# A change to a kernel

A Trainium2 kernel in Tile for eight cores. Each change is traced through the code before it is run; then its result is given, and at the end why.

## The inputs

From the reference program:

~~~python
kernel_name = 'mk_conv_preact_d2_conv_nhwc128_db3f7d'
~~~

The reference program's inputs, by name, type and shape, before any split over the cores:

~~~text
x: bfloat16 [64, 56, 56, 128]
L0_conv_qkv_w: bfloat16 [128, 384]
L0_conv_qkv_b: bfloat16 [384]
L0_conv_proj_w: bfloat16 [128, 128]
L0_conv_proj_b: bfloat16 [128]
L1_conv_qkv_w: bfloat16 [128, 384]
L1_conv_qkv_b: bfloat16 [384]
L1_conv_proj_w: bfloat16 [128, 128]
L1_conv_proj_b: bfloat16 [128]
L1_conv_bias_table: bfloat16 [169, 4]
~~~

## The kernel

This version passes the check below.

~~~python
import numpy as np
import ml_dtypes
import concourse.bass as bass
from concourse import mybir
from concourse.kernels.custom_comms.operand import get_peer_info
from concourse.libnrt import ArmIdentity
F32 = mybir.dt.float32
BF16 = mybir.dt.bfloat16
ALU = mybir.AluOpType
ACTF = mybir.ActivationFunctionType
ET = mybir.EngineType
NIMG = 8
HW = 56
PIT = 60
EPS = 1e-5
SCALES = (128.0 ** -0.5, 32.0 ** -0.5)
def input_shard_spec():
    return {"x": (("core_a", "core_b", "hbm"), None, None, None)}
def fv(base, off, dims):
    return bass.AP(base.tensor, base.offset + off, [base.ap[0], *dims])
def _patch_cols(fn):
    m = np.zeros((64, 49), np.float32)
    for k in range(49):
        for q in range(49):
            m[k, q] = fn(k // 7, k % 7, q // 7, q % 7)
    return m
def _masks():
    right = _patch_cols(lambda r, c, a, b: 0.0 if (c < 4) == (b < 4) else -1e9)
    bottom = _patch_cols(lambda r, c, a, b: 0.0 if (r < 4) == (a < 4) else -1e9)
    corner = np.minimum(right, bottom)
    edge = np.concatenate([np.zeros((64, 49), np.float32), right], 0)
    low = np.zeros((128, 4, 49), np.float32)
    for p in range(4):
        low[:64, p] = bottom
        low[64:, p] = corner if p == 3 else bottom
    return np.concatenate([edge, low.reshape(128, 196)], 1)
def kernel(tc, ins, outs):
    nc = tc.nc
    x, out = ins["x"], outs[0]
    ident_np = np.eye(128, dtype=np.float32)
    grp = np.kron(np.eye(32, dtype=np.float32), np.ones((4, 4), np.float32))
    kmask = np.zeros((64, 1), np.float32)
    kmask[:49] = 1.0
    kmask = np.concatenate([kmask, kmask], 0)
    ident_d = nc.inline_tensor(ident_np.astype(ml_dtypes.bfloat16), name="c_ident")
    flip_np = np.zeros((49, 128), np.float32)
    for k in range(49):
        flip_np[48 - k, k] = flip_np[48 - k, 64 + k] = 1.0
    flip_d = nc.inline_tensor(flip_np.astype(ml_dtypes.bfloat16), name="c_flip")
    mask_d = nc.inline_tensor(_masks().astype(ml_dtypes.bfloat16), name="c_mask")
    f32_d = nc.inline_tensor(np.concatenate([grp, kmask], 1), name="c_f32")
    landing = nc.dram_tensor("landing", [8, NIMG, 112, 3584], BF16)
    tabd = nc.dram_tensor("tabd", [4, 169], BF16)
    tabx = nc.dram_tensor("tabx", [7, 364], BF16)
    pa_of = {}
    for k in range(128):
        a = ArmIdentity(k, n=128)
        pa_of[a.logical] = a.pa
    import contextlib
    with contextlib.ExitStack() as es:
        const = es.enter_context(tc.sbuf_pool(name="const", bufs=1))
        big = es.enter_context(tc.sbuf_pool(name="big", bufs=2))
        rowp = es.enter_context(tc.sbuf_pool(name="rowp", bufs=3))
        small = es.enter_context(tc.sbuf_pool(name="small", bufs=4))
        psS = es.enter_context(tc.psum_pool(name="psS", bufs=2))
        psG = es.enter_context(tc.psum_pool(name="psG", bufs=6))
        def load_x(i):
            t = big.tile([112, 4, 896], BF16, name="xt")
            nc.sync.dma_start(
                out=t[:],
                in_=x[i].flatten().rearrange("(b p f) -> p b f", p=112, f=896),
            )
            return t
        x_first = load_x(0)
        ident = const.tile([128, 128], BF16, name="ident")
        nc.scalar.dma_start(out=ident[:], in_=ident_d[:, :])
        f32c = const.tile([128, 129], F32, name="f32c")
        nc.scalar.dma_start(out=f32c[:], in_=f32_d[:, :])
        flip = const.tile([49, 128], BF16, name="flip")
        nc.scalar.dma_start(out=flip[:], in_=flip_d[:, :])
        gmat, kmsk = f32c[:, 0:128], f32c[:, 128:129]
        wqkv, wp, bqkv, pb = [], [], [], []
        for l in range(2):
            w = const.tile([128, 384], BF16, name=f"wqkv{l}")
            nc.scalar.dma_start(out=w[:], in_=ins[f"L{l}_conv_qkv_w"][:, :])
            wqkv.append(w)
            b = const.tile([128, 3], BF16, name=f"bqkv{l}")
            nc.scalar.dma_start(out=b[:], in_=ins[f"L{l}_conv_qkv_b"][:].rearrange("(t p) -> p t", p=128))
            bqkv.append(b)
            p = const.tile([128, 128], BF16, name=f"wp{l}")
            nc.scalar.dma_start(out=p[:], in_=ins[f"L{l}_conv_proj_w"][:, :])
            wp.append(p)
            b = const.tile([128, 1], BF16, name=f"pb{l}")
            nc.scalar.dma_start(out=b[:], in_=ins[f"L{l}_conv_proj_b"][:].rearrange("(p o) -> p o", o=1))
            pb.append(b)
        maskt = const.tile([128, 245], BF16, name="maskt")
        nc.scalar.dma_start(out=maskt[:], in_=mask_d[:, :])
        relb = const.tile([49, 4, 49], BF16, name="relb")
        tab4 = const.tile([4, 169], BF16, name="tab4")
        nc.sync.dma_start(out=tab4[:], in_=ins["L1_conv_bias_table"][:, :].rearrange("t h -> h t"))
        nc.sync.dma_start(out=tabd[:, :], in_=tab4[:])
        nc.sync.dma_start(
            out=bass.AP(tabx, 0, [[91, 4], [364, 7], [1, 91]]),
            in_=bass.AP(tabd, 0, [[169, 4], [13, 7], [1, 91]]),
        )
        for rk in range(7):
            nc.sync.dma_start(
                out=relb[rk * 7 : rk * 7 + 7].rearrange("p h (a b) -> p (h a) b", b=7),
                in_=bass.AP(tabx, rk * 364, [[1, 7], [13, 28], [1, 7]]),
            )
        ones = const.tile([128, 1], BF16, name="ones")
        nc.vector.memset(ones[:], 1.0)
        mhalf = const.tile([128, 1], F32, name="mhalf")
        nc.gpsimd.memset(mhalf[:], -0.5)
        bq = []
        for l in range(2):
            b = const.tile([128, 1], F32, name=f"bq{l}")
            nc.vector.tensor_copy(out=b[:], in_=bqkv[l][:, 0:1])
            bq.append(b)
        cl = []
        for l in range(2):
            pc = psG.tile([128, 512], F32, name="g")
            nc.tensor.matmul(pc[:, 0:1], wp[l][:], bqkv[l][:, 2:3], start=True, stop=True)
            c = const.tile([128, 1], F32, name=f"cl{l}")
            nc.vector.tensor_tensor(out=c[:], in0=pc[:, 0:1], in1=pb[l][:], op=ALU.add)
            cl.append(c)
        c01 = const.tile([128, 1], F32, name="c01")
        nc.vector.tensor_tensor(out=c01[:], in0=cl[0][:], in1=cl[1][:], op=ALU.add)
        NB = 6
        kbs, pts, vbds, at2s, qxs = [], [], [], [], []
        for j in range(NB):
            t = const.tile([128, 8, 64], BF16, name=f"kb{j}")
            nc.gpsimd.memset(t[:], 0.0)
            kbs.append(t)
            t = const.tile([128, 800], BF16, name=f"pt{j}")
            nc.gpsimd.memset(t[:, 784:800], 1.0)
            pts.append(t)
            t = const.tile([128, 4, 4, 2, 34], BF16, name=f"vbd{j}")
            nc.gpsimd.memset(t[:], 0.0)
            for ab in range(2):
                lo = ab * 64
                nc.gpsimd.tensor_copy(
                    out=t[lo : lo + 64, :, :, ab, 32].rearrange("p a b -> p (a b)"),
                    in_=kmsk[lo : lo + 64].to_broadcast([64, 16]),
                )
            vbds.append(t)
        for j in range(2):
            t = const.tile([128, 896], BF16, name=f"at2_{j}")
            nc.gpsimd.memset(t[:, 784:896], 0.0)
            at2s.append(t)
        for j in range(3):
            t = const.tile([128, 4, 784], BF16, name=f"qx{j}")
            nc.gpsimd.memset(t[:], 0.0)
            qxs.append(t)
        xn0s, xn1s, x1s = [], [], []
        for j in range(2):
            t = const.tile([128, 64, 64], BF16, name=f"xn0_{j}")
            nc.gpsimd.memset(t[:], 0.0)
            xn0s.append(t)
            t = const.tile([128, 64, 64], BF16, name=f"xn1_{j}")
            nc.gpsimd.memset(t[:], 0.0)
            xn1s.append(t)
        for j in range(4):
            t = const.tile([128, 3248], BF16, name=f"x1_{j}")
            nc.gpsimd.memset(t[:, 3136:3248], 0.0)
            x1s.append(t)
        def group_norm_coeffs(ab, count, shift):
            pg = psG.tile([128, 512], F32, name="g")
            nc.tensor.matmul(pg[:, 0:2], gmat, ab[:], start=True, stop=True)
            st = small.tile([128, 8], F32, name="st")
            nc.vector.tensor_scalar(out=st[:, 0:2], in0=pg[:, 0:2], scalar1=1.0 / count, scalar2=None, op0=ALU.mult)
            nc.vector.tensor_tensor(out=st[:, 2:3], in0=st[:, 0:1], in1=st[:, 0:1], op=ALU.mult)
            nc.vector.tensor_tensor(out=st[:, 3:4], in0=st[:, 1:2], in1=st[:, 2:3], op=ALU.subtract)
            nc.vector.tensor_scalar(out=st[:, 3:4], in0=st[:, 3:4], scalar1=0.0, scalar2=EPS, op0=ALU.max, op1=ALU.add)
            sc = small.tile([128, 2], F32, name="sc")
            nc.gpsimd.tensor_tensor(out=sc[:, 0:1], in0=st[:, 3:4], in1=mhalf[:], op=ALU.pow)
            if shift is not None:
                nc.vector.tensor_tensor(out=st[:, 4:5], in0=st[:, 0:1], in1=shift[:], op=ALU.add)
                mean = st[:, 4:5]
            else:
                mean = st[:, 0:1]
            nc.vector.scalar_tensor_tensor(
                out=sc[:, 1:2], in0=mean, scalar=-1.0, in1=sc[:, 0:1], op0=ALU.mult, op1=ALU.mult
            )
            return sc
        def norm(o, i_, sc):
            nc.gpsimd.tensor_scalar(
                out=o, in0=i_, scalar1=sc[:, 0:1], scalar2=sc[:, 1:2], op0=ALU.mult, op1=ALU.add
            )
        xTs, x0c, x1c, st0, ots, qps = {}, {}, {}, {}, {}, {}
        def prep0_block(i, b):
            xt = xts[i]
            if b == 0:
                xTs[i] = big.tile([128, 56, PIT], BF16, name="xT")
                st0[i] = psG.tile([128, 512], F32, name="g")
            xT, pgm = xTs[i], st0[i]
            pt = psG.tile([128, 7, 112], BF16, name="g")
            for c in range(7):
                xj = xt[:, b, c * 128 : (c + 1) * 128]
                first, last = (b == 0 and c == 0), (b == 3 and c == 6)
                nc.tensor.matmul(pgm[:, 0:128], xj, xj, start=first, stop=last, skip_group_check=True)
                nc.tensor.matmul(pgm[:, 128:129], xj, ones[:112], start=False, stop=last, skip_group_check=True)
                nc.tensor.transpose(pt[:, c, :], xj, ident[:112, :112])
            ys = slice(14 * b, 14 * b + 14)
            dst = xT[:, ys, 0:56].rearrange("p y (w c) -> p c y w", c=7)
            src = pt[:].rearrange("p c (y w) -> p c y w", w=8)
            wrap = xT[:, ys, 56:59].rearrange("p y c -> p c y")
            if b % 2 == 0:
                nc.scalar.copy(out=dst, in_=src)
                nc.scalar.copy(out=wrap, in_=src[:, 0:3, :, 0])
            else:
                nc.vector.tensor_copy(out=dst, in_=src)
                nc.vector.tensor_copy(out=wrap, in_=src[:, 0:3, :, 0])
        def prep0_stats(i):
            pgm = st0.pop(i)
            ab = small.tile([128, 2], F32, name="ab")
            junk = small.tile([128, 128], BF16, name="junk")
            nc.vector.scalar_tensor_tensor(
                out=junk[:], in0=pgm[:, 0:128], scalar=1.0, in1=ident[:], op0=ALU.mult, op1=ALU.mult,
                accum_out=ab[:, 1:2],
            )
            nc.vector.tensor_copy(out=ab[:, 0:1], in_=pgm[:, 128:129])
            st0["ab0", i] = ab
        def prep0_coeffs(i):
            x0c[i] = group_norm_coeffs(st0.pop(("ab0", i)), 4.0 * 3136, None)
        def prep1_coeffs(i):
            x1c[i] = group_norm_coeffs(st0.pop(("ab1", i)), 4.0, cl[1])
        def norm0(i, wr):
            xT, xn = xTs[i], xn0s[i % 2]
            for r0, n, y in ([(0, 7, 7 * wr + 3)] if wr < 7 else [(0, 4, 52), (4, 3, 0)]):
                norm(
                    xn[:, 8 * wr : 8 * wr + 8, 7 * r0 : 7 * (r0 + n)].rearrange("p w (r c) -> p w r c", c=7),
                    xT[:, y : y + n, 3:59].rearrange("p r (w c) -> p w r c", c=7), x0c[i],
                )
        def norm1(i, wr):
            xr = x1s[i % 4][:, 0:3136].rearrange("p (y x) -> p y x", x=HW)
            norm(
                xn1s[i % 2][:, 8 * wr : 8 * wr + 8, 0:49].rearrange("p w (r c) -> p w r c", c=7),
                xr[:, 7 * wr : 7 * wr + 7, :].rearrange("p r (w c) -> p w r c", c=7), x1c[i],
            )
        def prep1_stats(i):
            stats = st0.pop(("s", i))
            mv = small.tile([128, 2], F32, name="mv")
            nc.vector.bn_aggr(out=mv[:], in_=stats[:])
            ab = small.tile([128, 2], F32, name="ab")
            nc.vector.tensor_tensor(out=ab[:, 0:1], in0=mv[:, 0:1], in1=cl[1][:], op=ALU.subtract)
            nc.vector.tensor_tensor(out=ab[:, 1:2], in0=ab[:, 0:1], in1=ab[:, 0:1], op=ALU.mult)
            nc.vector.tensor_tensor(out=ab[:, 1:2], in0=ab[:, 1:2], in1=mv[:, 1:2], op=ALU.add)
            st0["ab1", i] = ab
        def on(k):
            return 0 <= k < len(stream)
        def stage_qkv(n):
            l, i, wr = stream[n]
            xn = (xn0s if l == 0 else xn1s)[i % 2]
            kb, vbd = kbs[n % NB], vbds[n % NB]
            rhs = xn[:, 8 * wr : 8 * wr + 8, 0:49]
            if n % 2 == 0:
                qps[n // 2] = rowp.tile([128, 784], BF16, name="q")
            q = qps[n // 2]
            pk = psG.tile([128, 512], F32, name="g")
            nc.tensor.matmul(pk[:, 0:392], wqkv[l][:, 128:256], rhs, start=True, stop=True)
            nc.scalar.copy(out=kb[:, :, 0:49], in_=pk[:, 0:392].rearrange("p (a b) -> p a b", a=8))
            pq = psG.tile([128, 512], F32, name="g")
            nc.tensor.matmul(pq[:, 0:392], wqkv[l][:, 0:128], rhs, start=True, stop=True)
            nc.vector.tensor_scalar(
                out=q[:, (n % 2) * 392 : (n % 2 + 1) * 392], in0=pq[:, 0:392], scalar1=bq[l][:],
                scalar2=SCALES[l], op0=ALU.add, op1=ALU.mult,
            )
            if n % 2 == 1:
                qx = qxs[(n // 2) % 3]
                for h in range(4):
                    hs = slice(32 * h, 32 * h + 32)
                    nc.sync.dma_start(out=qx[hs, h, :], in_=q[hs, :])
            pv = psG.tile([128, 512], F32, name="g")
            for p in range(4):
                w = 8 * wr + 2 * p
                lhsT = xn[:, w : w + 2, :].rearrange("p w k -> p (w k)")
                nc.tensor.matmul(pv[:, p * 128 : (p + 1) * 128], lhsT, wqkv[l][:, 256:384], start=True, stop=True)
            vc = rowp.tile([128, 16, 32], BF16, name="vc")
            nc.scalar.copy(out=vc[:].rearrange("p a b -> p (a b)"), in_=pv[:])
            for ab in range(2):
                lo = ab * 64
                nc.gpsimd.tensor_copy(
                    out=vbd[lo : lo + 64, :, :, ab, 0:32].rearrange("p a b d -> p (a b) d").bitcast(F32),
                    in_=vc[lo : lo + 64].bitcast(F32),
                )
        def score_bias(n, g):
            l, i, wr = stream[n]
            ps = psS.tile([128, 512], F32, name="S")
            biased = True
            if l == 1:
                nc.tensor.matmul(
                    ps[:, 0:392], flip[:],
                    relb[:].rearrange("p a b -> p (a b)").unsqueeze(1).to_broadcast([49, 2, 196]),
                    start=True, stop=False, skip_group_check=True,
                )
            elif wr == 7:
                m = maskt[:, 49 + 98 * g : 49 + 98 * g + 98].rearrange("p (a b) -> p a b", a=2)
                nc.tensor.matmul(
                    ps[:, 0:392], ident[:], m.unsqueeze(2).to_broadcast([128, 2, 4, 49]),
                    start=True, stop=False, skip_group_check=True,
                )
            elif g == 1:
                nc.tensor.matmul(
                    ps[:, 196:392], ident[:], maskt[:, 0:49].unsqueeze(1).to_broadcast([128, 4, 49]),
                    start=True, stop=False, skip_group_check=True,
                )
            else:
                biased = False
            return ps, biased
        def scores(n, g, ps, biased):
            kb, pt, qx = kbs[n % NB], pts[n % NB], qxs[(n // 2) % 3]
            qo = (n % 2) * 392
            for pp in range(2):
                for ab in range(2):
                    w = 4 * g + 2 * pp + ab
                    nc.tensor.matmul(
                        ps[64 * ab : 64 * ab + 64, pp * 196 : (pp + 1) * 196],
                        kb[:, w, :],
                        qx[:, :, qo + w * 49 : qo + w * 49 + 49],
                        start=not biased, stop=True, skip_group_check=True,
                    )
            nc.scalar.activation(out=pt[:, g * 392 : (g + 1) * 392], in_=ps[:, 0:392], func=ACTF.Exp)
        def av(n, pg):
            pt, vbd = pts[n % NB], vbds[n % NB]
            pa = psG.tile([128, 512], F32, name="g")
            for pp in range(2):
                p = 2 * pg + pp
                for h in range(4):
                    o = (p * 4 + h) * 49
                    nc.tensor.matmul(
                        pa[64 * pp : 64 * pp + 64, h * 68 : (h + 1) * 68],
                        pt[:, o : o + 64],
                        vbd[:, p, h].rearrange("p a b -> p (a b)"),
                        start=True, stop=True, skip_group_check=True,
                    )
            pav = pa[:, 0:272].rearrange("p (g d) -> p g d", d=34)
            rt = small.tile([128, 8], F32, name="rt")
            nc.vector.reciprocal(rt[:], pav[:, :, 32])
            an = rowp.tile([128, 2, 128], BF16, name=f"an{pg}")
            nc.vector.tensor_tensor(
                out=an[:].rearrange("p a (h d) -> p h a d", h=4),
                in0=pav[:, :, 0:32].rearrange("p (h a) d -> p h a d", a=2),
                in1=rt[:].rearrange("p (h a) -> p h a", a=2).unsqueeze(3).to_broadcast([128, 4, 2, 32]),
                op=ALU.mult,
            )
            return an
        def attend(n, m):
            sb = [score_bias(n, g) for g in range(2)] if on(n) else None
            ans = []
            for g in range(2):
                if on(n):
                    scores(n, g, *sb[g])
                if on(m):
                    ans.append(av(m, g))
            return ans
        def stage_transpose(n, ans):
            l, i, wr = stream[n]
            pT = psG.tile([128, 512], BF16, name="g")
            for pg in range(2):
                for ab in range(2):
                    o = pT[:, pg * 256 : pg * 256 + 256].rearrange("p (a b q) -> p a b q", a=2, b=2)[:, :, ab, :]
                    nc.tensor.transpose(o, ans[pg][:, ab, :], ident[:])
            if l == 0:
                dst = rowp.tile([128, 392], BF16, name="aT")
                d = dst[:]
            else:
                dst = at2s[(wr // 2) % 2]
                d = dst[:, (wr % 2) * 392 : (wr % 2 + 1) * 392]
            nc.scalar.copy(
                out=d.rearrange("p (r w c) -> p w r c", r=7, w=8),
                in_=pT[:].rearrange("p (w k) -> p w k", w=8)[:, :, 0:49].rearrange("p w (r c) -> p w r c", r=7),
            )
            return dst
        def stage_out0(n, aT):
            l, i, wr = stream[n]
            xT, x1 = xTs[i], x1s[i % 4]
            if wr == 0:
                st0["s", i] = small.tile([128, 8, 6], F32, name="stats")
            stats = st0["s", i]
            av = aT[:].rearrange("p (r x) -> p r x", x=56)
            pp = psG.tile([128, 512], F32, name="g")
            po = pp[:, 0:392].rearrange("p (r x) -> p r x", x=56)
            nc.tensor.matmul(po[:, :, 3:56], wp[0][:], av[:, :, 0:53], start=True, stop=True, skip_group_check=True)
            nc.tensor.matmul(po[:, :, 0:3], wp[0][:], av[:, :, 53:56], start=True, stop=True, skip_group_check=True)
            pieces = [(0, 7, 7 * wr + 3)] if wr < 7 else [(0, 4, 52), (4, 3, 0)]
            for a, n_, yy in pieces:
                nc.vector.scalar_tensor_tensor(
                    out=x1[:, yy * 56 : (yy + n_) * 56].rearrange("p (r x) -> p r x", x=56),
                    in0=po[:, a : a + n_, :], scalar=c01[:], in1=xT[:, yy : yy + n_, 0:56],
                    op0=ALU.add, op1=ALU.add,
                )
            ch = [wr] if 1 <= wr < 7 else ([7, 0] if wr == 7 else [])
            for c in ch:
                nc.vector.bn_stats(out=stats[:, c, :], in_=x1[:, c * 392 : (c + 1) * 392])
            if wr == 7:
                prep1_stats(i)
        def stage_out1(n, at):
            l, i, wr = stream[n]
            if wr == 0:
                ots[i] = big.tile([112, 4, 896], BF16, name="ot")
            if wr % 2 == 0:
                return
            b, ot, x1 = wr // 2, ots[i], x1s[i % 4]
            for c0, m in ((0, 4), (4, 3)):
                po = psG.tile([128, 512], F32, name="g")
                for c in range(c0, c0 + m):
                    o = po[:, (c - c0) * 128 : (c - c0 + 1) * 128]
                    lo = fv(at[:], c, [[7, 128]])
                    lx = fv(x1[:], b * 784 + c, [[7, 128]])
                    nc.tensor.matmul(o, lo, wp[1][:], start=True, stop=False, skip_group_check=True)
                    nc.tensor.matmul(o, lx, ident[:], start=False, stop=True, skip_group_check=True)
                d = ot[:, b, c0 * 128 : (c0 + m) * 128]
                if c0 == 0:
                    nc.vector.tensor_copy(out=d, in_=po[:112, 0 : m * 128])
                else:
                    nc.scalar.copy(out=d, in_=po[:112, 0 : m * 128])
        q0 = [(0, i, w) for i in range(NIMG) for w in range(8)]
        q1 = [(1, i, w) for i in range(NIMG) for w in range(8)]
        stream, pos = [], {}
        while q0 or q1:
            e = q1[0] if q1 else None
            ok = e is not None and len(stream) >= pos.get((0, e[1], 7), 1 << 30) + 12
            if ok and (not q0 or stream[-1][0] == 0):
                e = q1.pop(0)
            elif q0:
                e = q0.pop(0)
            else:
                e = q1.pop(0)
            pos[e] = len(stream)
            stream.append(e)
        pieces_at = {}
        def at(n, fn, *a):
            pieces_at.setdefault(max(n, -1), []).append((n, lambda: fn(*a)))
        xts = {0: x_first}
        def load(i):
            xts[i] = load_x(i)
        for i in range(NIMG):
            base = pos[0, i, 0]
            if i:
                at(base - 18, load, i)
            for b in range(4):
                at(base - 14 + 2 * b if i > 1 else (base - 9 + b if i else -1), prep0_block, i, b)
            at(base - 5 if i else -1, prep0_stats, i)
            at(base - 4 if i else -1, prep0_coeffs, i)
            at(pos[0, i, 7] + 9, prep1_coeffs, i)
            for w in range(8):
                at(pos[0, i, w] - 3, norm0, i, w)
                at(max(pos[1, i, w] - 3, pos[0, i, 7] + 9), norm1, i, w)
        chunks = [(i, 0, 4) for i in range(NIMG - 1)] + [(NIMG - 1, b, 1) for b in range(4)]
        with tc.collective(
            replica_groups=[list(range(8))], shared_outs=[landing[:, :, :, :]], sems=len(chunks)
        ) as cc:
            def lv(r, ch):
                i, b, n = ch
                return landing[r, i].rearrange("p f -> (p f)")[b * 112 * 896 : (b + n) * 112 * 896].rearrange(
                    "(p f) -> p f", p=112
                )
            def outv(r, ch):
                i, b, n = ch
                return out[r * NIMG + i].flatten()[b * 112 * 896 : (b + n) * 112 * 896].rearrange(
                    "(b p f) -> p b f", p=112, f=896
                )
            def exchange(k, ot, drain):
                for arm in tc.SwitchCoreId([ET.Pool, ET.SP]):
                    rank = arm.logical % 8
                    b0 = arm.logical - rank
                    if k is not None:
                        ch = chunks[k]
                        src = ot[:, ch[1] : ch[1] + ch[2], :]
                        if rank == 0:
                            nc.sync.dma_start(out=outv(0, ch), in_=src)
                        else:
                            pr = get_peer_info(arm.pa, pa_of[b0])
                            cc.remote_dma(
                                lv(rank, ch), src.rearrange("p b f -> p (b f)"), remote_sem=cc.sems[k],
                                pid=pr.peer_pid, routing_id=pr.peer_routing_id, dma_engine_mask=pr.peer_dma_mask,
                            )
                    if rank == 0:
                        if k == 0:
                            cc.wait_entry_barrier(synchronizes=[])
                        for kk in drain:
                            ch = chunks[kk]
                            inc = sum(
                                get_peer_info(pa_of[b0 + r], pa_of[b0]).peer_dma_mask.bit_count() for r in range(1, 8)
                            )
                            cc.wait_inc(cc.sems[kk], inc, acquire=[lv(r, ch) for r in range(1, 8)])
                            for r in range(1, 8):
                                nc.sync.dma_start(
                                    out=outv(r, ch),
                                    in_=lv(r, ch).rearrange("p (b f) -> p b f", f=896),
                                )
            LS = 3
            state = {}
            kc = 0
            es.enter_context(tc.manual_schedule(engines={ET.PE}))
            for n in range(-1, len(stream) + LS + 4):
                for m, piece in pieces_at.get(n, ()):
                    piece()
                if n < 0:
                    continue
                state[n - LS - 1] = attend(n - LS, n - LS - 1)
                if on(n):
                    stage_qkv(n)
                if on(n - LS - 2):
                    state[n - LS - 2] = stage_transpose(n - LS - 2, state[n - LS - 2])
                m = n - LS - 3
                if on(m):
                    l, i, wr = stream[m]
                    a = state.pop(m)
                    if l == 0:
                        stage_out0(m, a)
                    else:
                        stage_out1(m, a)
                        if i < NIMG - 1 and wr == 7:
                            exchange(kc, ots[i], [kc - 1] if kc else [])
                            kc += 1
                        elif i == NIMG - 1 and wr % 2 == 1:
                            exchange(kc, ots[i], [kc - 1])
                            kc += 1
            exchange(None, None, [kc - 1])
~~~

## The check

Each version is built for the chip and then run in the instruction-level simulator with its race detector on. The run must end, and the outputs must be finite and agree with the reference within bounds. A version can fail by a data race, a semaphore race, a deadlock, NaN or inf, wrong values, a read of memory that it has not written, or a refusal by the build. The simulator fills memory that was never written with NaN and refuses most reads of bytes that still belong to an earlier tile. Tile gives a tile its slot at its first write; tiles of one tag take their slots in the order in which the code first writes them, while other ready work may be reordered; a deadlock over slots is found when the kernel is built.

## Change 1, to the kernel above

~~~diff
--- before.py
+++ after.py
@@ -60,12 +60,13 @@
     with contextlib.ExitStack() as es:
         const = es.enter_context(tc.sbuf_pool(name="const", bufs=1))
         big = es.enter_context(tc.sbuf_pool(name="big", bufs=2))
+        big3 = es.enter_context(tc.sbuf_pool(name="big3", bufs=3))
         rowp = es.enter_context(tc.sbuf_pool(name="rowp", bufs=3))
         small = es.enter_context(tc.sbuf_pool(name="small", bufs=4))
         psS = es.enter_context(tc.psum_pool(name="psS", bufs=2))
         psG = es.enter_context(tc.psum_pool(name="psG", bufs=6))
         def load_x(i):
-            t = big.tile([112, 4, 896], BF16, name="xt")
+            t = big3.tile([112, 4, 896], BF16, name="xt")
             nc.sync.dma_start(
                 out=t[:],
                 in_=x[i].flatten().rearrange("(b p f) -> p b f", p=112, f=896),
@@ -126,7 +127,7 @@
             cl.append(c)
         c01 = const.tile([128, 1], F32, name="c01")
         nc.vector.tensor_tensor(out=c01[:], in0=cl[0][:], in1=cl[1][:], op=ALU.add)
-        NB = 6
+        NB = 8
         kbs, pts, vbds, at2s, qxs = [], [], [], [], []
         for j in range(NB):
             t = const.tile([128, 8, 64], BF16, name=f"kb{j}")
@@ -148,7 +149,7 @@
             t = const.tile([128, 896], BF16, name=f"at2_{j}")
             nc.gpsimd.memset(t[:, 784:896], 0.0)
             at2s.append(t)
-        for j in range(3):
+        for j in range(4):
             t = const.tile([128, 4, 784], BF16, name=f"qx{j}")
             nc.gpsimd.memset(t[:], 0.0)
             qxs.append(t)
@@ -191,7 +192,7 @@
         def prep0_block(i, b):
             xt = xts[i]
             if b == 0:
-                xTs[i] = big.tile([128, 56, PIT], BF16, name="xT")
+                xTs[i] = big3.tile([128, 56, PIT], BF16, name="xT")
                 st0[i] = psG.tile([128, 512], F32, name="g")
             xT, pgm = xTs[i], st0[i]
             pt = psG.tile([128, 7, 112], BF16, name="g")
@@ -267,7 +268,7 @@
                 scalar2=SCALES[l], op0=ALU.add, op1=ALU.mult,
             )
             if n % 2 == 1:
-                qx = qxs[(n // 2) % 3]
+                qx = qxs[(n // 2) % 4]
                 for h in range(4):
                     hs = slice(32 * h, 32 * h + 32)
                     nc.sync.dma_start(out=qx[hs, h, :], in_=q[hs, :])
@@ -309,7 +310,7 @@
                 biased = False
             return ps, biased
         def scores(n, g, ps, biased):
-            kb, pt, qx = kbs[n % NB], pts[n % NB], qxs[(n // 2) % 3]
+            kb, pt, qx = kbs[n % NB], pts[n % NB], qxs[(n // 2) % 4]
             qo = (n % 2) * 392
             for pp in range(2):
                 for ab in range(2):
@@ -420,7 +421,7 @@
         stream, pos = [], {}
         while q0 or q1:
             e = q1[0] if q1 else None
-            ok = e is not None and len(stream) >= pos.get((0, e[1], 7), 1 << 30) + 12
+            ok = e is not None and len(stream) >= pos.get((0, e[1], 7), 1 << 30) + 14
             if ok and (not q0 or stream[-1][0] == 0):
                 e = q1.pop(0)
             elif q0:
@@ -443,10 +444,10 @@
                 at(base - 14 + 2 * b if i > 1 else (base - 9 + b if i else -1), prep0_block, i, b)
             at(base - 5 if i else -1, prep0_stats, i)
             at(base - 4 if i else -1, prep0_coeffs, i)
-            at(pos[0, i, 7] + 9, prep1_coeffs, i)
+            at(pos[0, i, 7] + 11, prep1_coeffs, i)
             for w in range(8):
                 at(pos[0, i, w] - 3, norm0, i, w)
-                at(max(pos[1, i, w] - 3, pos[0, i, 7] + 9), norm1, i, w)
+                at(max(pos[1, i, w] - 3, pos[0, i, 7] + 11), norm1, i, w)
         chunks = [(i, 0, 4) for i in range(NIMG - 1)] + [(NIMG - 1, b, 1) for b in range(4)]
         with tc.collective(
             replica_groups=[list(range(8))], shared_outs=[landing[:, :, :, :]], sems=len(chunks)
@@ -490,7 +491,7 @@
                                     out=outv(r, ch),
                                     in_=lv(r, ch).rearrange("p (b f) -> p b f", f=896),
                                 )
-            LS = 3
+            LS = 5
             state = {}
             kc = 0
             es.enter_context(tc.manual_schedule(engines={ET.PE}))
~~~

### Trace

1. Hunks in order.
 - New pool `big3`, bufs=3. `xt` moves into it: slots 2→3.
 - `NB` 6→8: two more each of `kb`, `pt`, `vbd`.
 - `qxs` 3→4.
 - `xT` moves to `big3`: slots 2→3.
 - Modulus 3→4 at the write of `qx` in `stage_qkv`, and again at its read in `scores`.
 - Stream guard +12→+14.
 - `prep1_coeffs` and the floor of `norm1` +9→+11.
 - `LS` 3→5, which shifts every later stage.
 - No PSUM pool, collective semaphore or tile shape is altered.

2. Space, bytes per partition, rounded up to 32.
 - Small constants: ident 256, f32c 544, flip 256, wqkv 1536, bqkv 64, wp 512, pb 64, maskt 512, relb 416, tab4 352, and the `[128,1]` tiles 224, giving 4736.
 - `kb` 1024 + `pt` 1600 + `vbd` 2176 = 4800, times 8 = 38400.
 - at2 3584; qx 4×6272 = 25088; xn 4×8192 = 32768; x1 4×6496 = 25984. Const is 130560.
 - big3: 3×(7168+6720) = 41664. big (`ot` only): 14336.
 - rowp: 3×(1568+1024+512+512+800) = 13248. small: 4×608 = 2432.
 - Sum 202240. The Trainium skill's SBUF page puts usable space at about 208 KiB, leaving about 10,600. It fits.

3. The stream by hand. `pos[0,0,7]` = 7, so layer 1 may begin at length 21. Positions 0..20 are layer 0. (1,0,0) is at 21, (0,2,5) at 22, and then the layers alternate. Layer-0 index j≥21 sits at 2j−20, and layer-1 index k at 21+2k. Layer 0 ends with j=63 at 106. Layer 1 then runs consecutively: k=43 at 107, k=56 at 120, k=63 at 127. Once q0 is empty the last `else` pops without the guard, so image 7 needs its own test: `pos[0,7,7]`+14 = 120, and (1,7,0) is at 120. The guard is met exactly.

4. Are the layer-1 coefficients ready? `stage_out0` runs at pos+LS+3 = pos+8, and its `prep1_stats` fires for wr 7 at `pos[0,i,7]`+8. `prep1_coeffs` is at +11, so `st0["ab1", i]` exists when popped. `norm1` is registered after `prep1_coeffs`, and same-iteration pieces run in that order. Image 0: out at 15, coefficients and first norm at 18, qkv at 21. Image 7: 114, 117, 120. Middle image 4: `pos[0,4,7]` = 58, out 66, coefficients 69, (1,4,0) at 85. The key exists and the data is complete each time.

5. Rings tied to `LS`.
 - `kb`: written at iteration n, read by `scores` at n+5, rewritten at n+8.
 - `vbd`: written at n, read by `av` at n+6, rewritten at n+8. Six buffers would have had `av` read at n+6 just ahead of the rewrite; eight leave more room.
 - `pt`: written at n+5, read at n+6, rewritten at n+13.
 - `qx`: pair j is written at 2j+1, read at 2j+5 and 2j+6, and rewritten at 2j+9. Both index lines use `% 4`.
 No content is replaced before its reader in code order, and Tile supplies the waits.

6. Who initialises the new buffers? `for j in range(NB)` zeroes `kb` and `vbd`, sets `pt[:, 784:800]` and writes column 32 of `vbd`; `for j in range(4)` zeroes `qx`. The other `pt` columns come from the two Exp writes, g=0 and g=1, in the iteration before `av`. The 64-column read at the last o = 735 stops at 799. Every byte has a writer.

7. Tail of the pipeline. The loop runs to 128+5+4−1 = 136. The last `stage_out1`, m=127, needs n=135. `stage_transpose` for m runs one iteration after `av` and one before the output stage, all through `LS`. The early `state` entries with negative keys are guarded by `on`. The last chunk is issued at 135, and `exchange(None, ...)` drains it. Nothing is dropped.

8. `xT` slots. xT(3) is first written by `prep0_block(3,0)` at `pos[0,3,0]`−14 = 28−14 = 14. It needs the slot of xT(0), whose last read is `stage_out0` of (0,0,7) at 7+8 = 15. Is the one-iteration inversion a deadlock? That output stage needs the `aT` copy on ScalarE from iteration 14, while the waiting `xT` copy (b=0) is also on ScalarE. Only PE is in `manual_schedule(engines={ET.PE})`, so ScalarE's ready `aT` copy may pass the one waiting for a slot. PE itself must reach iteration 15 on the `g` slots: pt(3,0) and pgm(3) are held. pgm(2) was released by `prep0_stats` at 11, so four of six remain. `stage_qkv`, `av` and the transposes take their tiles without waiting on xT(3), so PE proceeds and xT(0) is freed.

9. The same count under the old constants: xT(2) at iteration 2 needed xT(0), last read at 7+6 = 13, with four `pt` blocks and one pgm possibly held. The change loosens that, since images 0, 1 and 2 now each own a slot. Later images: xT(4) at 30 against xT(1)'s last read at 23; xT(5) at 46 against 34. No inversion remains there.

10. `xt`: loads 0, 1 and 2 take the three slots at or before −1. Load 3 is at 28−18 = 10, long after image 0's four blocks. Every `load` precedes its `prep0_block`, and in list −1 load(1) is registered before block (1,0).

11. Wider-lived content.
 - `x1s[i % 4]`: image 4 starts writing at 44+8 = 52; image 0's last `stage_out1` is at 35+8 = 43.
 - `xn1s`: `norm1(2,0)` is at 50, after the reads of image 0 end at 35.
 - `xn0s`: `norm0(2,0)` is at 13 against its read at 0.
 These close on position arithmetic.

12. `small` tags, bufs=4. `sc` lives from coefficients to last norm: x1c0 18..32, x0c3 24..39, x1c1 26..48, x1c2 37..64, x0c4 40..55, x1c3 53..80, x0c5 56..71, x1c4 69..96. At most three are live at once. `ab` is held one iteration for layer 0 and three for layer 1, so at most a couple overlap. `stats` lives from one image's second output to its last. No slot cycle appears.

13. PSUM and collective. `psS` still gives two `S` tiles per `attend`, both consumed in it. From image 2 on, each pgm lives base−14 to base−5: 14..23 for image 3, 30..39 for image 4, so these do not overlap. The exchange keeps its order, its chunk count (7+4 = 11 calls with k set) and its semaphore per chunk; image 0's first call only moves to 35+8 = 43. `ot` keeps two slots.

14. Weighing. The riskiest new access is the first write of xT(3) at iteration 14, ahead of the last read of xT(0) at 15. It closes because only PE is pinned and four `g` slots stay free. The second is image 7's layer-1 start, which meets its spacing with equality at 120. No fault was found, so the version is expected to pass.

Verdict before the run: it passes the check (chance of passing: 91 in 100).

### Result

The version passed the check.

## Why change 1 passed

A near version deadlocked:

~~~text
concourse.bass_interp.DeadlockException: Deadlock detected!
Tile xT_520 (needed by I-544, InstTensorCopy from kernel.py::209) is waiting for a slot of tag 'xT' (without tag= or offset=, a tile's tag is its name) of pool 'big' (bufs=2); all of that tag's slots are held by xT_265, xT_382.
Tile xt_3531 (needed by I-3532, InstDMACopy from kernel.py::69) is waiting for a slot of tag 'xt' (without tag= or offset=, a tile's tag is its name) of pool 'big' (bufs=2); all of that tag's slots are held by xt_2263, xt_981.
[cut]
~~~

From that version to this one:

~~~diff
--- before.py
+++ after.py
@@ -61,4 +61,5 @@
         const = es.enter_context(tc.sbuf_pool(name="const", bufs=1))
         big = es.enter_context(tc.sbuf_pool(name="big", bufs=2))
+        big3 = es.enter_context(tc.sbuf_pool(name="big3", bufs=3))
         rowp = es.enter_context(tc.sbuf_pool(name="rowp", bufs=3))
         small = es.enter_context(tc.sbuf_pool(name="small", bufs=4))
@@ -66,5 +67,5 @@
         psG = es.enter_context(tc.psum_pool(name="psG", bufs=6))
         def load_x(i):
-            t = big.tile([112, 4, 896], BF16, name="xt")
+            t = big3.tile([112, 4, 896], BF16, name="xt")
             nc.sync.dma_start(
                 out=t[:],
@@ -192,5 +193,5 @@
             xt = xts[i]
             if b == 0:
-                xTs[i] = big.tile([128, 56, PIT], BF16, name="xT")
+                xTs[i] = big3.tile([128, 56, PIT], BF16, name="xT")
                 st0[i] = psG.tile([128, 512], F32, name="g")
             xT, pgm = xTs[i], st0[i]
~~~

Three `xT` slots keep this version from deadlocking. At `LS = 5`, xT(0) is last read by `stage_out0` of (0,0,7), at iteration 7+8 = 15, but block (2,0) first writes xT(2) at 16-14 = 2.

In the near version xT has two slots. The message says xT_520 waits while xT_265 and xT_382 hold both; counting tiles and instructions in code order gives those ids to images 2, 0 and 1. The four `pt` tiles of image 2, at 2, 4, 6 and 8, then cannot drain. pgm(2) is released at 11, but block (3,0) at 28-14 = 14 takes pgm(3) and pt(3,0): 4+2 = 6, all of `psG`. PE is in `manual_schedule`, so it stops at the next `g` tile, `pa` of `av(8, 0)`, and never reaches the matmuls at 15 that free xT(0). The xt wait is likely downstream: by their ids those are probably images 3 to 5.

`xTs[i] = big3.tile(...)` with bufs=3 gives xT(2) its own slot, so image 2 drains. At 14 pt(3,0) waits for xT(0) and pgm(3) stays open for its later blocks, and the other four `g` slots carry PE to 15.

Before the change two slots sufficed: the last read was at 13, and block (3,0) came at 30-14 = 16. The rule is Tile's slot rule, from the message and code. The deadlock gave no program.

The trace in hindsight. The forecast was right. Step 8 decided it: it saw that xT(3) at 14 precedes the last read of xT(0) at 15, and counted four free `g` slots with PE pinned. Recounts agree: 202240 bytes with about 10,600 left, (1,7,0) at 120, the ring distances, the lifetimes of `sc`, and 11 exchange calls. Step 9 looked at two slots only under the old constants, where five `g` slots could be held; it did not count them with the new `LS`, where six are. Step 8 relies on ready ScalarE work passing a blocked copy, as Tile allows outside `manual_schedule`. The pass settles that doubt and the equality at 120 for the build and simulator only; nothing here was run on a chip.

To carry over. When a pipeline is deepened under a pinned PE order, compare each tile's first write with the last read of the tile whose slot it needs. Count the PSUM slots held by everything blocked in between, including the next image's first block.
